# A change to a kernel

A Trainium2 kernel in Tile. Each change is traced through the code before it is run; then its result is given, and at the end why.

## The kernel

This version passes the check below.

~~~python
from contextlib import ExitStack
import concourse.bass as bass
import concourse.tile as tile
from concourse import mybir
from concourse.bass import ts
from concourse.masks import make_identity
from concourse._compat import with_exitstack
FP = mybir.dt.float32
I32 = mybir.dt.int32
AF = mybir.ActivationFunctionType
ALU = mybir.AluOpType
AX = mybir.AxisListType
PSUM = bass.MemoryType.PSUM
P = 128
EPS = 1e-5
L2_EPS = 1e-12
HEADS = 16
SCALE = 16.0
ROOT_SCALE = 4.0
FAR = -3.0e38
@with_exitstack
def tile_adaln_attention_moe(
    ctx: ExitStack,
    tc: tile.TileContext,
    x: bass.AP,
    g_norm: bass.AP,
    wq: bass.AP,
    wkv: bass.AP,
    wout: bass.AP,
    g_out: bass.AP,
    router: bass.AP,
    w1: bass.AP,
    w2: bass.AP,
    cT: bass.AP,
    wmod: bass.AP,
    out: bass.AP,
):
    nc = tc.nc
    B, N, D = x.shape
    DC = D // P
    T = B * N
    NT = T // P
    TPB = N // P
    HID = wq.shape[1]
    DH = HID // HEADS
    QB = 512
    QT = QB // P
    NBLK = T // QB
    NJ = N // P
    PAIR = 2
    E = router.shape[1]
    I2 = w1.shape[2]
    I = I2 // 2
    FC = E * I // P
    IR = I - P
    TOP = 2
    SETS = ((0, (NBLK - 1) * QT), ((NBLK - 1) * QT, NT))
    def tiles_for(n):
        return (TOP * n * P + E * (P - 1)) // P
    NM = [tiles_for(t1 - t0) for t0, t1 in SETS]
    MOST = max(t1 - t0 for t0, t1 in SETS)
    xt = x.rearrange("b (t p) d -> p (b t) d", p=P)
    ot = out.rearrange("b (t p) d -> p (b t) d", p=P)
    const = ctx.enter_context(tc.tile_pool(name="const", bufs=1))
    keep = ctx.enter_context(tc.tile_pool(name="keep", bufs=1))
    xs = keep.tile([P, NT, D], FP, name="xs")
    WEIGHT, TO, BATCH, ROW = D, D + 1, D + 2, D + 4
    rows = keep.tile([P, NT, ROW], FP, name="rows")
    hT = rows[:, :, :D].rearrange("p t (c q) -> p t c q", q=P)
    chosen = keep.tile([P, NT, TOP, E], FP, name="chosen")
    share = keep.tile([P, NT], FP, name="share")
    place = keep.tile([P, NT, TOP], FP, name="place")
    place_i = keep.tile([P, NT, TOP], I32, name="place_i")
    second_to = keep.tile([P, NT], I32, name="second_to")
    at_w1 = [keep.tile([P, n], I32, name=f"at_w1_{i}") for i, n in enumerate(NM)]
    at_w2 = [keep.tile([P, n], I32, name=f"at_w2_{i}") for i, n in enumerate(NM)]
    wkv_sb = const.tile([P, DC, 2 * DH], FP, name="wkv_sb")
    wq_sb = const.tile([P, DC, HID], FP, tag="wq", name="wq_sb")
    wout_sb = const.tile([P, HEADS, D], FP, name="wout_sb")
    rt_sb = const.tile([P, DC, E], FP, name="rt_sb")
    cT_sb = const.tile([P, DC, B], FP, name="cT_sb")
    gn_col = const.tile([P, DC], FP, name="gn_col")
    wmod_sb = keep.tile([P, DC, 6 * D], FP, tag="w1", name="wmod_sb")
    wmod_in = wmod.rearrange("(c p) n -> p c n", p=P)
    wq_in = wq.rearrange("(c p) n -> p c n", p=P)
    nc.sync.dma_start(out=cT_sb, in_=cT.rearrange("(c p) b -> p c b", p=P))
    for t in range(PAIR):
        nc.sync.dma_start(out=xs[:, t, :], in_=xt[:, t, :])
    nc.sync.dma_start(out=wmod_sb[:, :, : 2 * D], in_=wmod_in[:, :, : 2 * D])
    for t in range(PAIR, QT):
        nc.sync.dma_start(out=xs[:, t, :], in_=xt[:, t, :])
    nc.sync.dma_start(out=gn_col, in_=g_norm.rearrange("(c p) -> p c", p=P))
    nc.sync.dma_start(out=wkv_sb, in_=wkv.rearrange("(c p) n -> p c n", p=P))
    nc.sync.dma_start(out=wq_sb[:, :, :QB], in_=wq_in[:, :, :QB])
    for t in range(QT, TPB):
        nc.sync.dma_start(out=xs[:, t, :], in_=xt[:, t, :])
    nc.sync.dma_start(out=wq_sb[:, :, QB:], in_=wq_in[:, :, QB:])
    nc.sync.dma_start(out=wmod_sb[:, :, 2 * D :], in_=wmod_in[:, :, 2 * D :])
    nc.sync.dma_start(out=xs[:, TPB:, :], in_=xt[:, TPB:, :])
    nc.sync.dma_start(out=wout_sb, in_=wout.rearrange("(h p) n -> p h n", p=P))
    nc.sync.dma_start(out=rt_sb, in_=router.rearrange("(c p) e -> p c e", p=P))
    ident = const.tile([P, P], FP, name="ident")
    make_identity(nc, ident)
    ones = const.tile([P, P], FP, name="ones")
    nc.vector.memset(ones, 1.0)
    before = const.tile([P, P], FP, name="before")
    nc.gpsimd.affine_select(
        before, ones, [[1, P]], ALU.is_gt, 0.0, base=0, channel_multiplier=-1
    )
    counts = const.tile([P, NM[0]], FP, name="counts")
    for m in range(NM[0]):
        nc.vector.memset(counts[:, m : m + 1], float(m))
    minus_half = const.tile([P, QT], FP, name="minus_half")
    nc.vector.memset(minus_half, -0.5)
    for i, (t0, t1) in enumerate(SETS):
        first_to = rows[:, t0:t1, TO].bitcast(I32)
        nc.gpsimd.iota(
            second_to[:, t0:t1], [[TOP * P, t1 - t0]], base=0, channel_multiplier=TOP
        )
        nc.vector.tensor_copy(first_to, second_to[:, t0:t1])
        nc.vector.tensor_scalar(second_to[:, t0:t1], second_to[:, t0:t1], 1, None, ALU.add)
    for b in range(B):
        nc.vector.memset(rows[:, b * TPB : (b + 1) * TPB, BATCH:], float(b))
    empty_to = const.tile([P, len(SETS)], I32, name="empty_to")
    for i, (t0, t1) in enumerate(SETS):
        nc.gpsimd.iota(
            empty_to[:, i : i + 1], [[0, 1]], base=TOP * (t1 - t0) * P, channel_multiplier=1
        )
    rank = const.tile([P, E], FP, name="rank")
    for e in range(E):
        nc.vector.memset(rank[:, e : e + 1], float(E - e))
    one_ca = const.tile([P, B, D], FP, name="one_ca")
    sa = const.tile([P, B, D], FP, name="sa")
    gg = const.tile([P, B, D], FP, name="gg")
    gb = const.tile([P, B, D], FP, name="gb")
    one_cb = const.tile([P, D], FP, name="one_cb")
    sb = const.tile([P, D], FP, name="sb")
    def rsqrt(out, src, scale, add):
        nc.gpsimd.tensor_scalar(out, src, scale, add, ALU.mult, ALU.add)
        nc.gpsimd.tensor_tensor(out, out, minus_half[:, : out.shape[1]], ALU.pow)
    def statistics(pool, rows, n, name):
        mv = pool.tile([P, QT, 2], FP, tag="mv", name=f"mv_{name}")[:, :n, :]
        for i, row in enumerate(rows):
            st = pool.tile([P, 6], FP, tag="st", name=f"st_{name}_{i}")
            nc.vector.bn_stats(st, row)
            nc.vector.bn_aggr(mv[:, i, :], st)
        rs = pool.tile([P, QT], FP, tag="rs", name=f"rs_{name}")[:, :n]
        rsqrt(rs, mv[:, :, 1], 1.0, EPS)
        return mv, rs
    dram = ctx.enter_context(tc.tile_pool(name="dram", bufs=1, space=bass.MemoryType.DRAM))
    sorted_x = [dram.tile([n * P, ROW], FP, name=f"sorted_x{i}") for i, n in enumerate(NM)]
    results = [
        dram.tile([(TOP * (t1 - t0) + 1) * P, D], FP, name=f"results{i}")
        for i, (t0, t1) in enumerate(SETS)
    ]
    EARLY = 3
    mx = ctx.enter_context(tc.tile_pool(name="mx", bufs=1))
    with ExitStack() as attn:
        big = attn.enter_context(tc.tile_pool(name="big", bufs=1))
        work = attn.enter_context(tc.tile_pool(name="work", bufs=2))
        small = attn.enter_context(tc.tile_pool(name="small", bufs=4))
        ps_s = attn.enter_context(tc.tile_pool(name="ps_s", bufs=3, space=PSUM))
        ps_o = attn.enter_context(tc.tile_pool(name="ps_o", bufs=2, space=PSUM))
        ps_m = attn.enter_context(tc.tile_pool(name="ps_m", bufs=3, space=PSUM))
        gout_bc = work.tile([P, QT, D], FP, tag="proj", name="gout_bc", bufs=1)[:, 0, :]
        nc.sync.dma_start(out=gout_bc, in_=g_out.partition_broadcast(P))
        sc = small.tile([P, DC, B], FP, tag="sc", name="sc", bufs=1)
        nc.scalar.activation(sc, cT_sb, AF.Silu)
        scb = work.tile([P, DC, B, P], FP, tag="scb", name="scb", bufs=1)
        nc.vector.tensor_copy(scb, sc.unsqueeze(3).to_broadcast([P, DC, B, P]))
        def mod_row(b, lo, n, name):
            ps = ps_m.tile([P, 2 * D], FP, tag="mm", name=f"{name}_{b}")
            for c in range(DC):
                nc.tensor.matmul(
                    ps[:, :n],
                    scb[:, c, b, :],
                    wmod_sb[:, c, lo : lo + n],
                    start=(c == 0),
                    stop=(c == DC - 1),
                )
            return ps
        def modulate_in(b):
            ps = mod_row(b, 0, 2 * D, "s_c")
            nc.vector.tensor_scalar(one_ca[:, b, :], ps[:, D:], 1.0, None, ALU.add)
            nc.scalar.copy(sa[:, b, :], ps[:, :D])
        def gate(dst, b, lo, name):
            ps = mod_row(b, lo, D, name)
            g = work.tile([P, D], FP, tag="h", name=f"g_{name}{b}")
            nc.vector.tensor_copy(g, ps[:, :D])
            mag = work.tile([P, D], FP, tag="z", name=f"mag_{name}{b}")
            nc.vector.scalar_tensor_tensor(mag, g, -1.0, g, ALU.mult, ALU.max)
            nc.vector.tensor_scalar(mag, mag, 0.25, None, ALU.max)
            nc.vector.tensor_scalar(g, g, 0.0, 2.0, ALU.is_ge, ALU.mult)
            nc.vector.scalar_tensor_tensor(dst, g, -1.0, mag, ALU.add, ALU.mult)
        def gate_a(b):
            gate(gg[:, b, :], b, 2 * D, "ga")
            nc.vector.tensor_tensor(gg[:, b, :], gg[:, b, :], gout_bc, ALU.mult)
        def gate_b(b):
            gate(gb[:, b, :], b, 5 * D, "gb")
        def modulate_moe(b):
            ps = mod_row(b, 3 * D, 2 * D, "s_b")
            nc.vector.tensor_scalar(one_cb, ps[:, D:], 1.0, None, ALU.add)
            nc.scalar.copy(sb, ps[:, :D])
        def clear_sorted():
            for i, (n, to) in enumerate(zip(NM, sorted_x)):
                zero = work.tile([P, ROW], FP, tag="h", name=f"zero_{i}")
                nc.vector.memset(zero, 0.0)
                nc.vector.tensor_copy(zero[:, TO : TO + 1].bitcast(I32), empty_to[:, i : i + 1])
                nc.sync.dma_start(
                    out=to.rearrange("(m p) d -> p m d", p=P),
                    in_=zero.unsqueeze(1).to_broadcast([P, n, ROW]),
                )
        w1_at = []
        def load_w1():
            w1_sb = keep.tile([P, E, DC, I2], FP, tag="w1", name="w1_sb")
            w1_in = w1.rearrange("(c p) e i -> p e c i", p=P)
            for c in range(DC):
                nc.sync.dma_start(out=w1_sb[:, :, c, :], in_=w1_in[:, :, c, :])
            w1_at.append(w1_sb)
        def load_w2():
            w2s = const.tile([P, E, 2, D], FP, tag="wq", name="w2s")
            w2_in = w2.rearrange("(e i) n -> i e n", i=I)
            nc.gpsimd.memset(w2s[:, :, 1, :], 0.0)
            nc.sync.dma_start(out=w2s[:, :, 0, :], in_=w2_in[:P])
            nc.sync.dma_start(out=w2s[:IR, :, 1, :], in_=w2_in[P:])
            w1_at.append(w2s)
        kT = big.tile([P, T], FP, name="kT")
        vs = big.tile([P, NT, DH], FP, name="vs")
        def normalised(src, n, scale, name):
            sq = work.tile([P, n, DH], FP, tag="sq", name=f"sq_{name}", bufs=1)
            rn = small.tile([P, n], FP, tag="rn", name=f"rn_{name}")
            nc.scalar.activation(sq, src, AF.Square)
            nc.vector.tensor_reduce(rn, sq, AX.X, ALU.add)
            rsqrt(rn, rn, 1.0 / ROOT_SCALE**2, L2_EPS / (scale * ROOT_SCALE) ** 2)
            vn = work.tile([P, n, DH], FP, tag=f"vn{n}", name=f"vn_{name}")
            nc.vector.tensor_tensor(
                vn, src, rn.unsqueeze(2).to_broadcast([P, n, DH]), ALU.mult
            )
            return vn
        z_of, kn_of = {}, {}
        def norm_in(t, h, mv, rs, i):
            b = t // TPB
            nc.vector.scalar_tensor_tensor(
                h, xs[:, t, :], mv[:, i, 0:1], one_ca[:, b, :], ALU.subtract, ALU.mult
            )
            nc.vector.scalar_tensor_tensor(
                h, h, rs[:, i : i + 1], sa[:, b, :], ALU.mult, ALU.add
            )
        def norm_again(t, h, mv, rs, i):
            z = work.tile([P, D], FP, tag="z", name=f"z_{t}")
            nc.vector.tensor_scalar(
                z, h, mv[:, i, 0:1], rs[:, i : i + 1], ALU.subtract, ALU.mult
            )
            z_of[t] = z
        def key_value(t, pool, tag):
            z = z_of.pop(t)
            tp = ps_m.tile([P, DC, P], FP, tag="mm", name=f"tp_{t}")
            for c in range(DC):
                nc.tensor.transpose(tp[:, c, :], z[:, ts(c, P)], ident)
            for c in range(DC):
                nc.scalar.activation(
                    hT[:, t, c, :], tp[:, c, :], AF.Copy, scale=gn_col[:, c : c + 1]
                )
            kv = pool.tile([P, 2, DH], FP, tag=tag, name=f"kv_{t}")
            for c in range(DC):
                nc.tensor.matmul(
                    kv.rearrange("p a d -> p (a d)"),
                    hT[:, t, c, :],
                    wkv_sb[:, c, :],
                    start=(c == 0),
                    stop=(c == DC - 1),
                )
            nc.scalar.copy(vs[:, t, :], kv[:, 1, :])
            return kv
        def normalised_keys(tiles, kvs):
            rn = small.tile([P, QT], FP, tag="rn", name=f"rnk_{tiles[0]}")[:, : len(tiles)]
            for i, kv in enumerate(kvs):
                sq = work.tile([P, HG, DH], FP, tag="sq", name=f"sqk_{tiles[i]}", bufs=1)
                nc.scalar.activation(sq[:, 0, :], kv[:, 0, :], AF.Square, accum_out=rn[:, i : i + 1])
            rsqrt(rn, rn, 1.0 / ROOT_SCALE**2, L2_EPS / ROOT_SCALE**2)
            for i, kv in enumerate(kvs):
                kn = work.tile([P, DH], FP, tag="vn1", name=f"vnk_{tiles[i]}")
                nc.vector.tensor_scalar(kn, kv[:, 0, :], rn[:, i : i + 1], None, ALU.mult)
                kn_of[tiles[i]] = kn
        def prep_norm(t):
            mv, rs = statistics(small, [xs[:, t, :]], 1, f"p{t}")
            h = work.tile([P, D], FP, tag="h", name=f"h_{t}")
            norm_in(t, h, mv, rs, 0)
            mv, rs = statistics(small, [h], 1, f"n{t}")
            norm_again(t, h, mv, rs, 0)
        def prep_kv(t):
            normalised_keys([t], [key_value(t, ps_m, "mm")])
        def prep_key(t):
            kp = ps_m.tile([P, P], FP, tag="mm", name=f"kp_{t}")
            nc.tensor.transpose(kp, kn_of.pop(t), ident)
            nc.scalar.copy(kT[:, ts(t, P)], kp)
        HG = QB // DH
        NG = HEADS // HG
        CW = P // HG
        class Queries:
            def __init__(self, blk):
                self.blk = blk
                self.groups = []
                self.units = [(g, i) for g in range(NG) for i in range(QT)]
                self.made = []
            def make(self, pool=ps_m, tag="mm"):
                g, i = self.units.pop(0)
                q = pool.tile([P, HG, DH], FP, tag=tag, name=f"q_{self.blk}_{i}_{g}")
                for c in range(DC):
                    nc.tensor.matmul(
                        q.rearrange("p h d -> p (h d)"),
                        hT[:, self.blk * QT + i, c, :],
                        wq_sb[:, c, ts(g, QB)],
                        start=(c == 0),
                        stop=(c == DC - 1),
                    )
                self.made.append((g, i, normalised(q, HG, SCALE, f"q{self.blk}_{i}_{g}")))
            def turn(self, only_act=False):
                g, i, qn = self.made.pop(0)
                tp = ps_m.tile([P, HG, P], FP, tag="mm", name=f"qp_{self.blk}_{i}_{g}")
                for j in range(HG):
                    nc.tensor.transpose(tp[:, j, :], qn[:, j, :], ident)
                if i == 0:
                    self.groups.append(
                        big.tile([P, HG, QB], FP, tag="qT", name=f"qT_{self.blk}_{g}", bufs=NG + 1)
                    )
                dst = self.groups[g][:, :, ts(i, P)]
                if i % 2 and not only_act:
                    nc.vector.tensor_copy(dst, tp)
                else:
                    nc.scalar.copy(dst, tp)
            def head(self, h):
                return self.groups[h // HG][:, h % HG, :]
        def attention(blk, q, steps, besides):
            b = blk * QB // N
            sums, outs, probs = {}, {}, {}
            left = {h: NJ for h in range(HEADS)}
            def score(h, j):
                s = ps_s.tile([P, QB], FP, tag="s", name=f"s_{blk}_{h}_{j}")
                nc.tensor.matmul(
                    s, kT[:, ts(b * NJ + j, P)], q.head(h), start=True, stop=True
                )
                p = work.tile([P, QB], FP, tag="p", name=f"p_{blk}_{h}_{j}", bufs=4)
                nc.scalar.activation(p, s, AF.Exp)
                probs[h, j] = p
            def gather(h, j):
                p = probs.pop((h, j))
                if j == 0:
                    outs[h] = ps_o.tile([P, QB], FP, tag="o", name=f"o_{blk}_{h}")
                    sums[h] = work.tile(
                        [P, QB], FP, tag="sum", name=f"sum_{blk}_{h}", bufs=HG + 1
                    )
                    probs[h] = p
                nc.tensor.matmul(
                    outs[h], vs[:, b * NJ + j, :], p, start=(j == 0), stop=(j == NJ - 1)
                )
                if j:
                    first = probs.pop(h) if j == 1 else sums[h]
                    nc.vector.tensor_tensor(sums[h], first, p, ALU.add)
                if j == NJ - 1:
                    nc.scalar.copy(q.head(h), outs.pop(h))
            def close(h0):
                den = ps_m.tile([P, QB], FP, tag="mm", name=f"den_{blk}_{h0}")
                for i in range(HG):
                    nc.tensor.matmul(
                        den[i * CW : (i + 1) * CW, :],
                        ones[:, :CW],
                        sums.pop(h0 + i),
                        start=True,
                        stop=True,
                    )
                rden = work.tile([P, QB], FP, tag="rden", name=f"rden_{blk}_{h0}", bufs=1)
                nc.vector.reciprocal(rden, den)
                spread = dram.tile([HG, QB], FP, tag="rden", name=f"spread_{blk}_{h0}", bufs=2)
                nc.sync.dma_start(out=spread, in_=rden[::CW, :])
                for i in range(HG):
                    wide = work.tile(
                        [P, QB], FP, tag="wide", name=f"wide_{blk}_{h0 + i}", bufs=HG
                    )
                    nc.sync.dma_start(out=wide, in_=spread[i, :].partition_broadcast(P))
                    nc.vector.tensor_tensor(
                        q.head(h0 + i), q.head(h0 + i), wide, ALU.mult
                    )
            AHEAD = 2
            for s in steps[:AHEAD]:
                score(*s)
            for n, (h, j) in enumerate(steps):
                for f in besides.pop(n, ()):
                    f()
                if n + AHEAD < len(steps):
                    score(*steps[n + AHEAD])
                gather(h, j)
                if j == 2 and h and h % HG == 0:
                    close(h - HG)
            assert not besides
            return lambda: close(HEADS - HG)
        def project(blk, q, last):
            o = work.tile([P, QT, D], FP, tag="proj", name=f"proj_{blk}", bufs=1)
            def heads(ps, i, lo, hi):
                for h in range(lo, hi):
                    nc.tensor.matmul(
                        ps,
                        q.head(h)[:, ts(i, P)],
                        wout_sb[:, h, :],
                        start=(h == 0),
                        stop=(h == HEADS - 1),
                    )
            first = HEADS - HG
            ps = [ps_m.tile([P, D], FP, tag="mm", name=f"pr_{blk}_{i}") for i in range(2)]
            heads(ps[0], 0, 0, 3)
            last()
            heads(ps[0], 0, 3, first)
            heads(ps[1], 1, 0, first)
            for i in range(2):
                heads(ps[i], i, first, HEADS)
                nc.scalar.copy(o[:, i, :], ps[i])
            for i in range(2, QT):
                ps = ps_m.tile([P, D], FP, tag="mm", name=f"pr_{blk}_{i}")
                heads(ps, i, 0, HEADS)
                nc.scalar.copy(o[:, i, :], ps)
            return o
        class Settle:
            def __init__(self, blk, o):
                self.blk, self.o = blk, o
                self.ls = keep.tile([P, QT, E], FP, tag="ls", name=f"ls_{blk}")
                self.pools(work, small, ps_m, "mm")
            def pools(self, wide, small, psum, tag):
                self.wide, self.small, self.psum, self.tag = wide, small, psum, tag
            def of_outputs(self):
                o = self.o
                self.mv, self.rs = statistics(
                    small, [o[:, i, :] for i in range(QT)], QT, f"o{self.blk}"
                )
            def residual(self, i0, i1):
                blk, o = self.blk, self.o
                b = blk * QB // N
                t0 = blk * QT
                for i in range(i0, i1):
                    nc.vector.tensor_scalar(
                        o[:, i, :], o[:, i, :], self.mv[:, i, 0:1], self.rs[:, i : i + 1],
                        ALU.subtract, ALU.mult,
                    )
                    nc.vector.tensor_tensor(o[:, i, :], o[:, i, :], gg[:, b, :], ALU.mult)
                at = xs[:, t0 + i0 : t0 + i1, :]
                nc.vector.tensor_tensor(at, at, o[:, i0:i1, :], ALU.add)
            def norms(self):
                blk = self.blk
                self.mv, self.rs = statistics(
                    self.small, [xs[:, blk * QT + i, :] for i in range(QT)], QT, f"x{blk}"
                )
            def logits(self, i):
                t = self.blk * QT + i
                row = rows[:, t, :D]
                nc.vector.scalar_tensor_tensor(
                    row, xs[:, t, :], self.mv[:, i, 0:1], one_cb, ALU.subtract, ALU.mult
                )
                nc.vector.scalar_tensor_tensor(
                    row, row, self.rs[:, i : i + 1], sb, ALU.mult, ALU.add
                )
                tp = self.psum.tile([P, DC, P], FP, tag=self.tag, name=f"tp2_{t}")
                for c in range(DC):
                    nc.tensor.transpose(tp[:, c, :], row[:, ts(c, P)], ident)
                rT = self.wide.tile([P, DC, P], FP, tag="h", name=f"rT_{t}")
                nc.scalar.copy(rT, tp)
                lg = self.psum.tile([P, E], FP, tag=self.tag, name=f"lg_{t}")
                for c in range(DC):
                    nc.tensor.matmul(
                        lg, rT[:, c, :], rt_sb[:, c, :], start=(c == 0), stop=(c == DC - 1)
                    )
                nc.vector.tensor_copy(self.ls[:, i, :], lg)
            def weights(self):
                blk, ls = self.blk, self.ls
                t0 = blk * QT
                def wide(a):
                    return a.unsqueeze(2).to_broadcast([P, QT, E])
                def largest(k):
                    m = self.small.tile([P, QT], FP, tag="m", name=f"m_{blk}_{k}")
                    at = chosen[:, t0 : t0 + QT, k, :]
                    nc.vector.tensor_reduce(m, ls, AX.X, ALU.max)
                    nc.vector.tensor_tensor(at, ls, wide(m), ALU.is_equal)
                    nc.vector.tensor_tensor(
                        at, at, rank.unsqueeze(1).to_broadcast([P, QT, E]), ALU.mult
                    )
                    r = self.small.tile([P, QT], FP, tag="r", name=f"r_{blk}_{k}")
                    nc.vector.tensor_reduce(r, at, AX.X, ALU.max)
                    nc.vector.tensor_tensor(at, at, wide(r), ALU.is_equal)
                    return m, at
                m1, at1 = largest(0)
                nc.vector.scalar_tensor_tensor(ls, at1, FAR, ls, ALU.mult, ALU.add)
                m2, at2 = largest(1)
                p1, e2 = rows[:, t0 : t0 + QT, WEIGHT], share[:, t0 : t0 + QT]
                nc.vector.tensor_tensor(e2, m2, m1, ALU.subtract)
                nc.scalar.activation(e2, e2, AF.Exp)
                nc.vector.tensor_scalar(p1, e2, 1.0, None, ALU.add)
                nc.vector.reciprocal(p1, p1)
                nc.vector.tensor_tensor(e2, e2, p1, ALU.mult)
        filled = [keep.tile([P, E], FP, name=f"filled_{i}") for i in range(len(SETS))]
        for f in filled:
            nc.vector.memset(f, 0.0)
        end = keep.tile([P, E], FP, name="end")
        filled_in = filled
        def count(blk, filled, work, psum, tag):
            t0 = blk * QT
            n = QT * TOP
            pairs = chosen[:, t0 : t0 + QT].rearrange("p t k e -> p (t k) e")
            ps = psum.tile([P, 2, n, E], FP, tag=tag, name=f"count_{blk}")
            for i, m in enumerate((before, ones)):
                nc.tensor.matmul(
                    ps[:, i].rearrange("p n e -> p (n e)"),
                    m,
                    pairs.rearrange("p n e -> p (n e)"),
                    start=True,
                    stop=True,
                )
            own = work.tile([P, n, E], FP, tag="z", name=f"own_{blk}")
            for i in range(n):
                nc.vector.tensor_tensor(own[:, i], ps[:, 0, i], filled, ALU.add)
                nc.vector.tensor_tensor(filled, filled, ps[:, 1, i], ALU.add)
            nc.vector.tensor_tensor(own, own, pairs, ALU.mult)
            nc.vector.tensor_reduce(
                place[:, t0 : t0 + QT].rearrange("p t k -> p (t k)"), own, AX.X, ALU.add
            )
        def bases(i, work):
            t0, t1 = SETS[i]
            filled = filled_in[i]
            over = work.tile([P, E, MOST], FP, tag="z", name=f"over_{i}")
            nc.vector.tensor_scalar(
                over, counts[:, :MOST].unsqueeze(1).to_broadcast([P, E, MOST]), float(P), None, ALU.mult
            )
            nc.vector.tensor_tensor(
                over, filled.unsqueeze(2).to_broadcast([P, E, MOST]), over, ALU.is_gt
            )
            nc.vector.tensor_reduce(filled, over, AX.X, ALU.add)
            nc.vector.tensor_copy(end[:, 0:1], filled[:, 0:1])
            for e in range(1, E):
                nc.vector.tensor_tensor(
                    end[:, e : e + 1], end[:, e - 1 : e], filled[:, e : e + 1], ALU.add
                )
            nc.vector.tensor_tensor(filled, end, filled, ALU.subtract)
            nc.vector.tensor_scalar(filled, filled, float(P), None, ALU.mult)
            n = (t1 - t0) * TOP
            base = work.tile([P, n, E], FP, tag="h", name=f"base_{i}")
            nc.vector.tensor_tensor(
                base,
                chosen[:, t0:t1].rearrange("p t k e -> p (t k) e"),
                filled.unsqueeze(1).to_broadcast([P, n, E]),
                ALU.mult,
            )
            first = work.tile([P, n], FP, tag="z", name=f"first_{i}")
            nc.vector.tensor_reduce(first, base, AX.X, ALU.add)
            nc.vector.tensor_tensor(
                place_i[:, t0:t1].rearrange("p t k -> p (t k)"),
                place[:, t0:t1].rearrange("p t k -> p (t k)"),
                first,
                ALU.add,
            )
            n = NM[i]
            past = work.tile([P, n, E], FP, tag="h", name=f"past_{i}")
            nc.vector.tensor_tensor(
                past,
                counts[:, :n].unsqueeze(2).to_broadcast([P, n, E]),
                end.unsqueeze(1).to_broadcast([P, n, E]),
                ALU.is_ge,
            )
            owner = work.tile([P, n], FP, tag="z", name=f"owner_{i}")
            nc.vector.tensor_reduce(owner, past, AX.X, ALU.add)
            nc.vector.tensor_scalar(owner, owner, float(E - 1), None, ALU.min)
            nc.vector.tensor_scalar(at_w1[i], owner, float(DC * I2), None, ALU.mult)
            nc.vector.tensor_scalar(at_w2[i], owner, float(2 * D), None, ALU.mult)
        def scatter(to, i, t):
            nc.gpsimd.indirect_dma_start(
                out=sorted_x[i],
                out_offset=bass.IndirectOffsetOnAxis(ap=to, axis=0),
                in_=rows[:, t, :],
                in_offset=None,
            )
        def scatter_some(k, t, n):
            to = work.tile([P, HG, DH], I32, tag="sq", name=f"to_{k}_{t}", bufs=1)[:, 0, :n]
            nc.vector.tensor_copy(to, place_i[:, t : t + n, k])
            for i in range(n):
                scatter(to[:, i : i + 1], 0, t + i)
        def choose_second(t0, t1):
            nc.gpsimd.tensor_copy(rows[:, t0:t1, WEIGHT], share[:, t0:t1])
            nc.gpsimd.tensor_copy(rows[:, t0:t1, TO].bitcast(I32), second_to[:, t0:t1])
        def warm(n, name):
            ps = ps_m.tile([P, QB], FP, tag="mm", name=f"warm_{name}")
            for _ in range(n):
                nc.tensor.matmul(
                    ps.rearrange("p (a b) -> p a b", b=P),
                    ones,
                    ones.unsqueeze(1).to_broadcast([P, QB // P, P]),
                    start=True,
                    stop=True,
                )
        q = Queries(0)
        pairs = [list(range(t, t + PAIR)) for t in range(0, QT, PAIR)]
        first = [statistics(small, [xs[:, t, :] for t in ts2], PAIR, f"p{ts2[0]}") for ts2 in pairs]
        warm(3, "a")
        modulate_in(0)
        warm(5, "b")
        second, hs = [], {}
        for ts2, (mv, rs) in zip(pairs, first):
            both = work.tile([P, QB], FP, tag="p", name=f"h_{ts2[0]}", bufs=4)
            for i, t in enumerate(ts2):
                hs[t] = both[:, ts(i, D)]
                norm_in(t, hs[t], mv, rs, i)
            second.append(statistics(small, [hs[t] for t in ts2], PAIR, f"n{ts2[0]}"))
        for n, (ts2, (mv, rs)) in enumerate(zip(pairs, second)):
            for i, t in enumerate(ts2):
                norm_again(t, hs[t], mv, rs, i)
            normalised_keys(ts2, [key_value(t, ps_o, "o") for t in ts2])
            for t in ts2:
                q.make(ps_s, "s")
            if n:
                for t in ts2:
                    q.turn(True)
            for t in ts2:
                prep_key(t)
        for t in ts2:
            q.turn(True)
        HALF = NJ // 2
        settle = None
        for blk in range(NBLK):
            steps = [(h, j) for h in range(HEADS) for j in range(NJ)]
            if blk == 0:
                steps[: 2 * NJ] = [
                    (h, j + k) for k in (0, HALF) for h in range(2) for j in range(HALF)
                ]
            besides = {n: [] for n in range(len(steps))}
            def at(h, j, f, *a):
                besides[h * NJ + j].append(lambda: f(*a))
            after = Queries(blk + 1) if blk + 1 < NBLK else None
            for h in range(HEADS):
                src = q if h < HEADS - HG else after
                if src is not None:
                    at(h, 0, src.make)
                    at(h, 4, src.turn)
            if settle is not None:
                for i in range(QT):
                    at(1 + i, 2, settle.logits, i)
                at(1 + QT, 2, settle.weights)
                at(1 + QT, 4, count, blk - 1, filled[0], work, ps_m, "mm")
            if blk == 0:
                for i, t in enumerate(range(QT, TPB)):
                    at(0, i, prep_norm, t)
                    at(0, i + 1, prep_kv, t)
                    at(0, i + 2, prep_key, t)
                for b in range(B):
                    at(2 + b, 3, gate_a, b)
                    at(2 + b, 6, gate_b, b)
                at(5, 3, modulate_moe, 0)
                at(5, 6, modulate_in, 1)
            if blk == 1:
                at(9, 0, clear_sorted)
            if blk == N // QB:
                at(QT + 3, 2, modulate_moe, 1)
                at(9, 0, load_w1)
            if blk == NBLK - 1:
                at(QT + 2, 2, bases, 0, work)
                times = [(k, t) for k in range(TOP) for t in range(0, SETS[0][1], 3)]
                for n, (k, t) in enumerate(times):
                    if k and not t:
                        at(QT + 3 + n, 2, choose_second, *SETS[0])
                    at(QT + 3 + n, 3, scatter_some, k, t, 3)
                at(HEADS - HG + 1, 0, load_w2)
            for t in range(TPB, NT):
                h = 8 + t - TPB
                if blk == 0:
                    at(h, 1, prep_norm, t)
                    at(h, 3, prep_kv, t)
                    at(h, 6, prep_key, t)
            last = attention(blk, q, steps, besides)
            settle = Settle(blk, project(blk, q, last))
            settle.of_outputs()
            if after is not None:
                settle.residual(0, QT)
                settle.norms()
            q = after
        w1_sb, w2s = w1_at
    with ExitStack() as moe:
        mg = moe.enter_context(tc.tile_pool(name="mg", bufs=3))
        ms = moe.enter_context(tc.tile_pool(name="ms", bufs=2))
        my = moe.enter_context(tc.tile_pool(name="my", bufs=4))
        ps_u = moe.enter_context(tc.tile_pool(name="ps_u", bufs=3, space=PSUM))
        ps_t = moe.enter_context(tc.tile_pool(name="ps_t", bufs=3, space=PSUM))
        ps_y = moe.enter_context(tc.tile_pool(name="ps_y", bufs=2, space=PSUM))
        TURNS = 3
        acts = [mg.tile([P, 2 * P], FP, name=f"sact_{i}", bufs=1) for i in range(TURNS)]
        for a in acts:
            nc.gpsimd.memset(a[:, I:], 0.0)
        w1_flat = w1_sb.rearrange("p e c i -> p (e c i)")
        w2_flat = w2s.rearrange("p e c d -> p (e c d)")
        last = (E - 1) * DC * I2
        RING = 12
        PRE = 7
        FETCH = sum(NM) - 1 - PRE
        def row_buffer(name):
            return mg.tile([P, TOP * D], FP, tag="x", name=name, bufs=RING)
        class Sorted:
            def __init__(self, i, m):
                self.i, self.at = i, m
                self.m = m + sum(NM[:i])
                if self.m < EARLY:
                    self.x = mx.tile([P, ROW], FP, name=f"x_{self.m}")
                else:
                    self.x = row_buffer(f"x_{self.m}")[:, :ROW]
                nc.sync.dma_start(out=self.x, in_=sorted_x[i][ts(m, P), :])
            def turn(self):
                m = self.m
                tp = ps_t.tile([P, DC, P], FP, tag="t", name=f"xp_{m}")
                for c in range(DC):
                    nc.tensor.transpose(tp[:, c, :], self.x[:, ts(c, P)], ident)
                self.xT = mg.tile([P, DC, P], FP, tag="xT", name=f"xT_{m}")
                nc.scalar.copy(self.xT, tp)
            def up(self):
                m = self.m
                at = nc.values_load(
                    at_w1[self.i][0:1, self.at : self.at + 1],
                    engines=[mybir.EngineType.PE],
                    min_val=0,
                    max_val=last,
                    skip_runtime_bounds_check_because="the expert's number is clamped",
                )
                u = ps_u.tile([P, I2], FP, tag="u", name=f"su_{m}")
                for c in range(DC):
                    nc.tensor.matmul(
                        u,
                        self.xT[:, c, :],
                        w1_flat[:, c * I2 :][:, bass.ds(at, I2)],
                        start=(c == 0),
                        stop=(c == DC - 1),
                    )
                g = mg.tile([P, I], FP, tag="g", name=f"sg_{m}")
                nc.scalar.activation(g, u[:, :I], AF.Silu)
                self.act = acts[m % TURNS]
                nc.vector.tensor_tensor(self.act[:, :I], g, u[:, I:], ALU.mult)
            def turn_back(self):
                m = self.m
                tp = ps_t.tile([P, 2, P], FP, tag="t", name=f"ap_{m}")
                for c in range(2):
                    nc.tensor.transpose(tp[:, c, :], self.act[:, ts(c, P)], ident)
                self.actT = mg.tile([P, 2, P], FP, tag="sactT", name=f"sactT_{m}")
                nc.scalar.copy(self.actT, tp)
            def down(self):
                m = self.m
                at = nc.values_load(
                    at_w2[self.i][0:1, self.at : self.at + 1],
                    engines=[mybir.EngineType.PE],
                    min_val=0,
                    max_val=(E - 1) * 2 * D,
                    skip_runtime_bounds_check_because="the expert's number is clamped",
                )
                y = ps_y.tile([P, D], FP, tag="y", name=f"sy_{m}")
                for c in range(2):
                    nc.tensor.matmul(
                        y,
                        self.actT[:, c, :],
                        w2_flat[:, c * D :][:, bass.ds(at, D)],
                        start=(c == 0),
                        stop=(c == 1),
                    )
                ysb = mg.tile([P, D], FP, tag="ysb", name=f"ysb_{m}", bufs=4)
                nc.vector.scalar_tensor_tensor(
                    ysb, y, self.x[:, WEIGHT : WEIGHT + 1], self.gate, ALU.mult, ALU.mult
                )
                nc.gpsimd.indirect_dma_start(
                    out=results[self.i],
                    out_offset=bass.IndirectOffsetOnAxis(
                        ap=self.x[:, TO : TO + 1].bitcast(I32), axis=0
                    ),
                    in_=ysb,
                    in_offset=None,
                )
            def gates(self):
                if self.i:
                    self.gate = gb[:, B - 1, :]
                    return
                self.gate = mg.tile([P, D], FP, tag="gate", name=f"gate_{self.m}")
                nc.vector.scalar_tensor_tensor(
                    self.gate, gb_more, self.x[:, BATCH : BATCH + 1], gb[:, 0, :],
                    ALU.mult, ALU.add,
                )
        def fetch(t):
            i = 0 if t < SETS[0][1] else 1
            at = t - SETS[i][0]
            y = row_buffer(f"y_{t}").rearrange("p (k d) -> p k d", k=TOP)
            nc.sync.dma_start(
                out=y,
                in_=results[i][TOP * at * P : TOP * (at + 1) * P, :].rearrange(
                    "(p k) d -> p k d", k=TOP
                ),
            )
            return y
        def combine(t, y):
            res = my.tile([P, D], FP, tag="res", name=f"res_{t}")
            nc.vector.tensor_tensor(res, y[:, 0, :], y[:, 1, :], ALU.add)
            nc.vector.tensor_tensor(res, res, xs[:, t, :], ALU.add)
            nc.sync.dma_start(out=ot[:, t, :], in_=res)
        settle.pools(mg, ms, ps_t, "t")
        gb_more = mg.tile([P, D], FP, name="gb_more", bufs=1)
        nc.vector.tensor_tensor(gb_more, gb[:, 1, :], gb[:, 0, :], ALU.subtract)
        which = [(i, m) for i, n in enumerate(NM) for m in range(n)]
        tiles = []
        fetched = []
        LAG = 4
        for m in range(len(which) + LAG):
            while len(tiles) < min(m + 1 + PRE, len(which)):
                tiles.append(Sorted(*which[len(tiles)]))
            if m < len(tiles):
                tiles[m].turn()
            if 0 <= m - 1 < len(tiles):
                tiles[m - 1].up()
            if 0 <= m - 3 < len(tiles):
                tiles[m - 3].gates()
                tiles[m - 3].turn_back()
            if 0 <= m - LAG < len(tiles):
                tiles[m - LAG].down()
            if m < QT:
                settle.residual(m, m + 1)
            elif m == QT:
                settle.norms()
            elif QT < m <= 2 * QT:
                settle.logits(m - QT - 1)
            elif m == 2 * QT + 1:
                settle.weights()
            elif m == 2 * QT + 2:
                count(NBLK - 1, filled[1], mg, ps_t, "t")
            elif m == 2 * QT + 3:
                bases(1, mg)
                for k in range(TOP):
                    if k:
                        choose_second(*SETS[1])
                    for t in range(*SETS[1]):
                        scatter(place_i[:, t, k : k + 1], 1, t)
            t = m - FETCH
            if 0 <= t < SETS[0][1]:
                fetched.append((t, fetch(t)))
            if t >= 2 and fetched:
                combine(*fetched.pop(0))
        while fetched:
            combine(*fetched.pop(0))
        for t in range(*SETS[1]):
            fetched.append((t, fetch(t)))
        while fetched:
            combine(*fetched.pop(0))
_OUT = ((2, 1024, 256), "float32")
def kernel(**inputs):
    import numpy as np
    import concourse.bacc as bacc
    from concourse.bass_utils import run_bass_kernel_spmd
    w2 = np.asarray(inputs["L0_ffn_w2"])
    laid = [
        ("x", inputs["L0_attn_x"]),
        ("g_norm", inputs["L0_attn_g_norm"]),
        ("wq", inputs["L0_attn_Wq"]),
        ("wkv", inputs["L0_attn_Wkv"]),
        ("wout", inputs["L0_attn_Wout"]),
        ("g_out", inputs["L0_attn_g_out"]),
        ("router", np.asarray(inputs["L0_ffn_router_w"]).T),
        ("w1", np.asarray(inputs["L0_ffn_w1"]).transpose(2, 0, 1)),
        ("w2", w2.transpose(0, 2, 1).reshape(-1, w2.shape[1])),
        ("cT", np.asarray(inputs["L0_c"]).T),
        ("wmod", inputs["L0_wmod"]),
    ]
    nc = bacc.Bacc("TRN2", target_bir_lowering=False, num_devices=1)
    arrays, args = {}, []
    for name, a in laid:
        a = np.ascontiguousarray(a)
        arrays[f"in_{name}_dram"] = a
        args.append(
            nc.dram_tensor(
                f"in_{name}_dram", a.shape, mybir.dt.from_np(a.dtype), kind="ExternalInput"
            ).ap()
        )
    shape, dtype = _OUT
    args.append(
        nc.dram_tensor(
            "out_dram", shape, mybir.dt.from_np(np.dtype(dtype)), kind="ExternalOutput"
        ).ap()
    )
    with tile.TileContext(nc) as tc:
        tile_adaln_attention_moe(tc, *args)
    r = run_bass_kernel_spmd(nc, [arrays], core_ids=[0])
    return r.results[0]["out_dram"]
~~~

## The check

Each version is built for the chip and then run in the instruction-level simulator with its race detector on. The run must end, and the outputs must be finite and agree with the reference within bounds. A version can fail by a data race, a semaphore race, a deadlock, NaN or inf, wrong values, a read of memory that it has not written, or a refusal by the build. The simulator fills memory that was never written with NaN and refuses most reads of bytes that still belong to an earlier tile. Tile gives a tile its slot at its first write; tiles of one tag take their slots in the order in which the code first writes them, while other ready work may be reordered; a deadlock over slots is found when the kernel is built.

## Change 1, to the kernel above

~~~diff
--- before.py
+++ after.py
@@ -153,6 +153,24 @@
         dram.tile([(TOP * (t1 - t0) + 1) * P, D], FP, name=f"results{i}")
         for i, (t0, t1) in enumerate(SETS)
     ]
+    class Scattered:
+        def __init__(self, name):
+            self.name, self.all = name, []
+        def add(self, ins):
+            ins = ins.ins
+            tc.declare_no_dep(ins, group=self.name, reason="each writes rows of its own")
+            tc.add_to_no_dep_group(self.name, ins)
+            self.all.append(ins)
+        def read(self, ins):
+            for s in self.all:
+                tc.add_manual_dep(
+                    ins.ins,
+                    s.name,
+                    mybir.DependencyInfo(mybir.DependencyClass.Sync, mybir.DependencyReason.DATA),
+                    reason="reads what they wrote",
+                )
+    into_x = [Scattered(f"into_x{i}") for i in range(len(SETS))]
+    into_results = [Scattered(f"into_results{i}") for i in range(len(SETS))]
     EARLY = 3
     mx = ctx.enter_context(tc.tile_pool(name="mx", bufs=1))
     with ExitStack() as attn:
@@ -568,12 +586,13 @@
             nc.vector.tensor_scalar(at_w1[i], owner, float(DC * I2), None, ALU.mult)
             nc.vector.tensor_scalar(at_w2[i], owner, float(2 * D), None, ALU.mult)
         def scatter(to, i, t):
-            nc.gpsimd.indirect_dma_start(
+            ins = nc.gpsimd.indirect_dma_start(
                 out=sorted_x[i],
                 out_offset=bass.IndirectOffsetOnAxis(ap=to, axis=0),
                 in_=rows[:, t, :],
                 in_offset=None,
             )
+            into_x[i].add(ins)
         def scatter_some(k, t, n):
             to = work.tile([P, HG, DH], I32, tag="sq", name=f"to_{k}_{t}", bufs=1)[:, 0, :n]
             nc.vector.tensor_copy(to, place_i[:, t : t + n, k])
@@ -680,6 +699,8 @@
     with ExitStack() as moe:
         mg = moe.enter_context(tc.tile_pool(name="mg", bufs=3))
         ms = moe.enter_context(tc.tile_pool(name="ms", bufs=2))
+        RING = 18
+        mr = moe.enter_context(tc.tile_pool(name="mr", bufs=RING))
         my = moe.enter_context(tc.tile_pool(name="my", bufs=4))
         ps_u = moe.enter_context(tc.tile_pool(name="ps_u", bufs=3, space=PSUM))
         ps_t = moe.enter_context(tc.tile_pool(name="ps_t", bufs=3, space=PSUM))
@@ -691,11 +712,9 @@
         w1_flat = w1_sb.rearrange("p e c i -> p (e c i)")
         w2_flat = w2s.rearrange("p e c d -> p (e c d)")
         last = (E - 1) * DC * I2
-        RING = 12
         PRE = 7
-        FETCH = sum(NM) - 1 - PRE
         def row_buffer(name):
-            return mg.tile([P, TOP * D], FP, tag="x", name=name, bufs=RING)
+            return mr.tile([P, TOP * D], FP, tag="x", name=name)
         class Sorted:
             def __init__(self, i, m):
                 self.i, self.at = i, m
@@ -704,7 +723,8 @@
                     self.x = mx.tile([P, ROW], FP, name=f"x_{self.m}")
                 else:
                     self.x = row_buffer(f"x_{self.m}")[:, :ROW]
-                nc.sync.dma_start(out=self.x, in_=sorted_x[i][ts(m, P), :])
+                load = nc.sync.dma_start(out=self.x, in_=sorted_x[i][ts(m, P), :])
+                into_x[i].read(load)
             def turn(self):
                 m = self.m
                 tp = ps_t.tile([P, DC, P], FP, tag="t", name=f"xp_{m}")
@@ -760,10 +780,10 @@
                         stop=(c == 1),
                     )
                 ysb = mg.tile([P, D], FP, tag="ysb", name=f"ysb_{m}", bufs=4)
-                nc.vector.scalar_tensor_tensor(
+                self.evicted = nc.vector.scalar_tensor_tensor(
                     ysb, y, self.x[:, WEIGHT : WEIGHT + 1], self.gate, ALU.mult, ALU.mult
                 )
-                nc.gpsimd.indirect_dma_start(
+                ins = nc.gpsimd.indirect_dma_start(
                     out=results[self.i],
                     out_offset=bass.IndirectOffsetOnAxis(
                         ap=self.x[:, TO : TO + 1].bitcast(I32), axis=0
@@ -771,6 +791,7 @@
                     in_=ysb,
                     in_offset=None,
                 )
+                into_results[self.i].add(ins)
             def gates(self):
                 if self.i:
                     self.gate = gb[:, B - 1, :]
@@ -784,12 +805,13 @@
             i = 0 if t < SETS[0][1] else 1
             at = t - SETS[i][0]
             y = row_buffer(f"y_{t}").rearrange("p (k d) -> p k d", k=TOP)
-            nc.sync.dma_start(
+            load = nc.sync.dma_start(
                 out=y,
                 in_=results[i][TOP * at * P : TOP * (at + 1) * P, :].rearrange(
                     "(p k) d -> p k d", k=TOP
                 ),
             )
+            into_results[i].read(load)
             return y
         def combine(t, y):
             res = my.tile([P, D], FP, tag="res", name=f"res_{t}")
@@ -801,7 +823,7 @@
         nc.vector.tensor_tensor(gb_more, gb[:, 1, :], gb[:, 0, :], ALU.subtract)
         which = [(i, m) for i, n in enumerate(NM) for m in range(n)]
         tiles = []
-        fetched = []
+        fetched, have = [], 0
         LAG = 4
         for m in range(len(which) + LAG):
             while len(tiles) < min(m + 1 + PRE, len(which)):
@@ -832,17 +854,19 @@
                         choose_second(*SETS[1])
                     for t in range(*SETS[1]):
                         scatter(place_i[:, t, k : k + 1], 1, t)
-            t = m - FETCH
-            if 0 <= t < SETS[0][1]:
-                fetched.append((t, fetch(t)))
-            if t >= 2 and fetched:
-                combine(*fetched.pop(0))
-        while fetched:
-            combine(*fetched.pop(0))
-        for t in range(*SETS[1]):
-            fetched.append((t, fetch(t)))
-        while fetched:
-            combine(*fetched.pop(0))
+            n = (m - (len(which) - 1 - PRE) + 1) * 4 // 3
+            for t in range(have, min(n, SETS[0][1])):
+                fetched.append((m, t, fetch(t)))
+                have = t + 1
+            while fetched and fetched[0][0] <= m - 2:
+                with tc.issue_after(tiles[m - LAG].evicted.ins):
+                    combine(*fetched.pop(0)[1:])
+        assert have == SETS[0][1]
+        for _, t, y in fetched:
+            combine(t, y)
+        fetched = [(t, fetch(t)) for t in range(*SETS[1])]
+        for t, y in fetched:
+            combine(t, y)
 _OUT = ((2, 1024, 256), "float32")
 def kernel(**inputs):
     import numpy as np
~~~

### Trace

1. The diff, hunk by hunk.
- `Scattered` is added. Its `add` puts an instruction in a no-dependency group, and its `read` draws Sync edges. `into_x` and `into_results` hold one object per set.
- `scatter` registers each write of `sorted_x[i]`.
- `mr`, with tag `x` and `RING = 18`, takes the ring out of `mg`, where it had 12 slots. `FETCH` goes.
- The `Sorted` load of `sorted_x` gets edges to the scatters.
- `down` keeps `self.evicted` and registers the scatter into `results[self.i]`.
- `fetch` gets edges to those scatters.
- The fetch schedule becomes 4 per 3 steps, and combines sit under `issue_after`.

2. Shapes. B=2, N=1024 and D=256, so NT=16, QT=4, NBLK=4, and SETS is (0,12) and (12,16). E is not printed. With E=8, NM is (3072+1016)//128=31 and (1024+1016)//128=15, a sum of 46. With E=4 it is 27 and 11, a sum of 38.

3. Does the ring still fit? A slot is 512 floats, 2 KiB, so 18 slots take 36 KiB against 24. The pools of `attn` are closed by then. They held kT 8, vs 8 and five qT of 8 KiB, plus about 45 KiB in `work`: near 100 KiB. The `moe` pools come to about 65 KiB. The peak stays in the attention phase.

4. Can the wider ring sit on `o`, which `settle.residual` still reads in the second phase? It may overlap those bytes. A tile's release depends on all its accessors, so a ring tile there waits for `residual(3,4)`. That instruction needs `o`, `gg` and `xs` only, never a ring tile, and can be taken as ready work. No cycle of slots forms.

5. Fetch schedule, with E=8. `n = (m - 38 + 1) * 4 // 3`.
- At m=37, n is 0.
- At m=38, n is 1, so t=0.
- At m=40, n is 4, so t=2 and 3.
- At m=46, n is 12, so t=10 and 11.
- The last m is 49 and n=16 is cut to 12.

The assertion holds. For E=4 the start is m=30, and again 12 is reached 8 steps later.

6. Are all set-0 result scatters registered before the first fetch? At m=38 `down` has run for index 34, and set 0 ends at 30. With E=4, m=30 has run index 26, and set 0 ends at exactly 26; `down` precedes `fetch` in the body. Set-1 fetches follow the whole loop, so their list is complete too.

7. Are the input scatters registered before the loads? Set 0's eight `scatter_some` calls sit at heads 7 to 14 of block 3. Set 1's scatters come at m=11, while the first set-1 load is created at m=24 (20 with E=4). The lists are complete.

8. Ring turnover. Fetch 0 reuses the slot 18 places back, `Sorted` 46-18. For t=0 that is 28, whose last reader runs at m=32. By t=11, `Sorted` tiles up to 39 have been read last by m=43, before m=46. The final fetches come after the loop, whose downs have all run by m=49. No wait is circular.

9. `issue_after(tiles[m - LAG].evicted.ins)`: at m=40 the index is 36 and at m=49 it is 45, both with `evicted` set in the same trip. The edge orders Vector work behind a Vector instruction that needs no combine. This closes.

10. Does the scatter into `sorted_x` remain behind `clear_sorted`? The clearing DMA is not a member of the group, so the first scatter keeps its edge. Later ones are issued on the same Pool sequencer, which passed that wait. Real rows get distinct `place_i` values (count within expert plus base), so among members the destination rows are indeed disjoint. `choose_second` rewrites `rows` and is outside the group, so its wait for the reads of `rows` stays.

11. Does the same claim, "each writes rows of its own", hold for `results`? Destinations come from `self.x[:, TO : TO + 1]`. For a real row they are 2·row or 2·row+1, unique. For a padding row the value is what `clear_sorted` laid down: `empty_to`, from `iota(... [[0, 1]], base=TOP * (t1 - t0) * P, channel_multiplier=1)`. That is base + p, with no term in m, and the clearing DMA broadcasts it with `to_broadcast([P, n, ROW])` to every tile. So partition p of each padded tile in a set goes to one row: set 0 gives 3072+p, set 1 gives 1024+p. The tensor has just one spare block, `(TOP * (t1 - t0) + 1) * P` rows.

12. Do two such tiles occur close together? Each expert's last tile is padded at its tail, so partition 127 is padding in almost all of them. In set 1, 1024 pairs occupy 15 tiles of 128 (E=8), 896 padding rows; several neighbours share a partition of padding. Trailing unused tiles would be padding on all 128 partitions and write exactly the same block.

13. What orders two of these scatters now? Formerly the write-after-write edge on `results[i]` did. `declare_no_dep` plus `add_to_no_dep_group` removes it between members. `ysb` has `bufs=4`, so scatter m+4's data waits for scatter m, but m to m+3 have separate slots and no wait on one another. Both are issued from Pool, but the Trainium skill's DMA page says that two DMAs through the same engine or queue are not ordered, and only the completion semaphore orders them. The `read` edges order the fetches behind the scatters, not one scatter behind another.

14. Does it reach the output? `fetch` stops at row `TOP * (at + 1) * P`, at most 3072 or 1024, so the spare block is never read. Real values stay right. The damage is limited to two unordered writes on the same DRAM bytes.

15. Weighing. Space, ring, fetch count and read edges all close. What remains is the shared spare block: padding rows of neighbouring tiles are written by DMAs whose ordering edge this change removes. The values would agree with the reference, so only the race detector can object. Whether it compares actual rows or gives DMAs of one queue an order is not printed, which leaves real doubt. The forecast is a data race on the spare rows of `results`.

Verdict before the run: it fails with a data race (chance of passing: 46 in 100).

### Result

The version failed with a data race.

~~~text
RaceCondition: Single-core race (core 0)
WRITE(results0_170) without proper synchronization with prior op WRITE(results0_170) that updates DMASW3_49 to 64, but this WRITE only waited on DMASW3_49 >= 48. Both are SDMA packets (numbered per (queue, engine) ring, over the whole run, in the order their producers registered them): prior is packet #27 on SWDGE queue 0 (qPoolDynamic) engine 8; current is packet #30 on SWDGE queue 0 (qPoolDynamic) engine 8: same ring (engine 8), but no packet from #27 up to (not including) #30 carries DMB or WB, and a bit on the later packet itself orders nothing before it. Remedy: DMB or WB on the earlier p [cut]
Prior Instruction I-6622 :  PL DMACopy wait:S[DVE_49]>=1189 out=[dt.float32@results0_170_set:[[256, 3200], [1, 256]]] in=[dt.float32@ysb_3_6618_set:[[256, 128], [1, 256]], dt.int32@x_3_6367_set+257:[[512, 128], [1, 1]], R[Pool_last_index_6620]] queue=qPoolDynamic mode=Copy oob_is_err=True cce_op=AluOpType.bypass single_packet=False ant_dge_precooked=False  update:S[DMASW3_49]+=16
Current Instruction I-6766 :  PL DMACopy wait:S[DVE_49]>=1214 out=[dt.float32@results0_170_set:[[256, 3200], [1, 256]]] in=[dt.float32@ysb_6_6762_set:[[256, 128], [1, 256]], dt.int32@x_6_6373_set+257:[[512, 128], [1, 1]], R[Pool_last_index_6764]] queue=qPoolDynamic mode=Copy oob_is_err=True cce_op=AluOpType.bypass single_packet=False ant_dge_precooked=False  update:S[DMASW6_49]+=16
~~~

## Trying a fix

Steps 11 to 13 found this: `results0_170`, 3200 rows, has one spare block. The scatter from `ysb_6`, offsets in `x_6`, waited for `DMASW3_49` >= 48, not 64, the count ending the one from `ysb_3`. Padding needs rows per tile, keeping the group's claim. The remedy is cut.

~~~diff
--- before.py
+++ after.py
@@ -122,8 +122,8 @@
     for b in range(B):
         nc.vector.memset(rows[:, b * TPB : (b + 1) * TPB, BATCH:], float(b))
-    empty_to = const.tile([P, len(SETS)], I32, name="empty_to")
+    empty_to = [const.tile([P, n], I32, name=f"empty_to_{i}") for i, n in enumerate(NM)]
     for i, (t0, t1) in enumerate(SETS):
         nc.gpsimd.iota(
-            empty_to[:, i : i + 1], [[0, 1]], base=TOP * (t1 - t0) * P, channel_multiplier=1
+            empty_to[i][:, :], [[P, NM[i]]], base=TOP * (t1 - t0) * P, channel_multiplier=1
         )
     rank = const.tile([P, E], FP, name="rank")
@@ -151,5 +151,5 @@
     sorted_x = [dram.tile([n * P, ROW], FP, name=f"sorted_x{i}") for i, n in enumerate(NM)]
     results = [
-        dram.tile([(TOP * (t1 - t0) + 1) * P, D], FP, name=f"results{i}")
+        dram.tile([(TOP * (t1 - t0) + NM[i]) * P, D], FP, name=f"results{i}")
         for i, (t0, t1) in enumerate(SETS)
     ]
@@ -224,8 +224,11 @@
                 zero = work.tile([P, ROW], FP, tag="h", name=f"zero_{i}")
                 nc.vector.memset(zero, 0.0)
-                nc.vector.tensor_copy(zero[:, TO : TO + 1].bitcast(I32), empty_to[:, i : i + 1])
                 nc.sync.dma_start(
                     out=to.rearrange("(m p) d -> p m d", p=P),
                     in_=zero.unsqueeze(1).to_broadcast([P, n, ROW]),
+                )
+                nc.sync.dma_start(
+                    out=to.rearrange("(m p) d -> p m d", p=P)[:, :, TO : TO + 1],
+                    in_=empty_to[i][:, :].bitcast(FP).unsqueeze(2),
                 )
         w1_at = []
~~~

Padding row p of tile m now goes to base + 128m + p, so no two scatters of a set share a row, and `results` has a spare block per tile. The new DMA of column `TO` overlaps the clearing DMA, but neither is in the group, so Tile orders them ahead of the first scatter. With E=8, `empty_to` takes 184 bytes a partition. The risks are that DMA's 4-byte runs and a second fault after the old stop; passing is likely. Chance of passing: 83 in 100.

The patched version passed the check.

The run confirms that distinct padding rows remove the race, with the no-dependency group intact; the patched version was not run on a chip. This cures the fault, since the group's claim is now true, and gives up no part of the change. Its price is more DRAM in `results`, a wider `empty_to` in SBUF, and one more DMA of 4-byte runs per set. The `sorted_x` scatters need no mending: their `place_i` rows are distinct.

## Why change 1 failed

Two SWDGE writes of the same DRAM bytes need an ordering, and by the message a shared ring gives none without a DMB or WB; the Trainium skill's DMA page leaves only the completion semaphore. The starting kernel shared the same rows but kept Tile's write-after-write edges.

On a chip, not run, only the checker objects: set-0 fetches end at row 3072, so the raced spare rows are never read.

The trace in hindsight. Steps 11 to 13 decided it, and they hold. Step 4 is wrong in one detail: `residual` also reads `self.mv` and `self.rs`, though still no ring tile, so its conclusion stands. The recount agrees on 31 and 15 tiles for E=8, 27 and 11 for E=4, 896 padding rows, and on `Sorted` tile 28 as one whose ring slot is reused. Step 13's window, "m to m+3", covers the reported tiles. The message settles step 15's doubt about DMAs of one queue: the same ring gave no order. The other doubt, actual rows or whole tensor, is answered indirectly: the message prints all 3200 rows, yet the patched version keeps the group and passes with distinct rows. E is not printed, so steps 2 and 5 to 7 took 8 and 4 as assumed cases, and steps 8, 9 and 12 took 8 alone.

To carry over. When a change declares indirect scatters independent, work out the destination index of the padding rows as well as the real ones, and across instructions. A shared dump block breaks the claim even if nothing reads it.
